# A change to a kernel

A Trainium2 kernel in raw Bass. Each change is traced through the code before it is run; then its result is given, and at the end why.

## The inputs

From the reference program:

~~~python
kernel_name = 'mk_perceiver_d1_seqx_r4_7f30c4'
~~~

The reference program's inputs, by name, type and shape:

~~~text
x: float32 [16, 64, 256]
ctx_1024: float32 [16, 1024, 256]
L0_xattn_cos: float32 [1024, 32]
L0_xattn_sin: float32 [1024, 32]
L0_xattn_ln_lat_g: float32 [256]
L0_xattn_ln_lat_b: float32 [256]
L0_xattn_ln_ctx_g: float32 [256]
L0_xattn_ln_ctx_b: float32 [256]
L0_xattn_Wq: float32 [256, 1024]
L0_xattn_Wkv: float32 [256, 2048]
L0_xattn_Wo: float32 [1024, 256]
L0_xattn_bo: float32 [256]
L0_attn_Wqkv: float32 [768, 256]
L0_attn_bqkv: float32 [768]
L0_attn_Wout: float32 [256, 256]
L0_attn_bout: float32 [256]
L0_attn_proj: float32 [16, 16, 64]
L0_ffn_Wg: float32 [256, 8]
L0_ffn_W1: float32 [8, 256, 1024]
L0_ffn_b1: float32 [8, 1024]
L0_ffn_W2: float32 [8, 1024, 256]
L0_ffn_b2: float32 [8, 256]
~~~

## The kernel

This version passes the check below. Parts that the changes do not touch are left out, as marked.

~~~python
from contextlib import ExitStack
import numpy as np
import concourse.bass as bass
from concourse import mybir
F32 = mybir.dt.float32
F32R = mybir.dt.float32r
U32 = mybir.dt.uint32
I32 = mybir.dt.int32
ALU = mybir.AluOpType
ACT = mybir.ActivationFunctionType
P = 128
B, N, D = 16, 64, 256
S = 1024
# ... lines 14 to 16 left out
KC = D // P
PAIRS = H // 2
ST = S // P
TOK = B * N
TT = TOK // P
# ... lines 22 to 26 left out
LOW, HIGH = float(np.exp(-CLIP)), float(np.exp(CLIP))
F = 1024
FT = F // P
E = 8
# ... lines 31 to 36 stand in the diff
APAIRS = AH // 2
WB, XB = 3, 3
def build(nc, x, ctx_1024, cos, sin, lat_g, lat_b, ctx_g, ctx_b, Wq, Wkv, Wo, bo, Wqkv, bqkv, Wout, bout, proj,
          Wg, W1, b1, W2, b2, out):
    with ExitStack() as ctx:
        def sem(name):
            return ctx.enter_context(nc.semaphore(name))
        def sb(name, shape, dt=F32, scope=ctx):
            return scope.enter_context(nc.sbuf_tensor(name, shape, dt))
        ident = sb("ident", [P, P])
        consts = sb("consts", [P, 8])
        vecs = sb("vecs", [P, 4, KC])
        bias = sb("bias", [P, 2, PAIRS])
# ... lines 50 to 64 left out
        ones = sb("ones", [P, P])
        iota = sb("iota", [P, GT])
        before = sb("before", [P, TT + 1, E])
        numbers = sb("numbers", [P, 1])
        wg = sb("wg", [P, KC, E])
# ... lines 70 to 106 left out
        lin = ctx.enter_context(ExitStack())
# ... lines 108 to 111 left out
        xfT = sb("xfT", [P, 2, D], F32, lin)
# ... lines 113 to 118 left out
        xn_all = sb("xn_all", [P, TOPK, TT, D + 2], F32, lin)
# ... lines 120 to 122 left out
        xsT = sb("xsT", [P, 2, KC, ROWS], F32, lin)
        wqkvT = sb("wqkvT", [P, KC, 3 * D], F32, lin)
        woutT = sb("woutT", [P, 2, D], F32, lin)
        feat_q = sb("feat_q", [P, 2, 4, 2, P], F32, lin)
        wo = sb("wo", [P, PAIRS, D], F32, lin)
        feat_k = sb("feat_k", [P, 2, 4, 2, P], F32, lin)
        am = sb("am", [P, 2, 2, APAIRS, N], F32, lin)
# ... lines 130 to 135 stand in the diff
        top_f = sb("top_f", [P, TT, 2], F32, lin)
# ... lines 137 to 143 stand in the diff
        of_slot = sb("of_slot", [P, TT, E], F32, lin)
        slot_of = sb("slot_of", [P, TT, TOPK, E], F32, lin)
        n_over = sb("n_over", [P, E, TOK // ROWS], F32, lin)
        n_upto = sb("n_upto", [P, E, E], F32, lin)
        group_in = sb("group_in", [P, GT, E], F32, lin)
        group_v = sb("group_v", [P, GT, E], F32, lin)
        group_r = sb("group_r", [P, GT], F32, lin)
        group_at = sb("group_at", [P, GT], I32, lin)
        group_cmp = sb("group_cmp", [P, GT, E], F32, lin)
        group_f = sb("group_f", [P, GT], F32, lin)
        group_expert = sb("group_expert", [P, GT], I32, lin)
        result_no = sb("result_no", [P, 2], U32, lin)
        w2_all = sb("w2_all", [P, E, FT, D], F32, lin)
        b2_all = sb("b2_all", [P, E, D], F32, lin)
        w1_two = sb("w1_two", [P, WB - 1, KC, F], F32, lin)
        w1 = [w1_two[:, 0], w1_two[:, 1], wo[:].rearrange("p (k a) d -> p k (a d)", k=KC)]
        xs = sb("xs", [P, XB, D + 2], F32, lin)
        gb2 = sb("gb2", [P, 2, D], F32, lin)
        ys = sb("ys", [P, 2, D], F32, lin)
        x_slots = nc.dram_tensor("x_slots", [E * TOK + ROWS, D + 2], F32, kind="Internal").ap()
        acc = nc.dram_tensor("acc", [TOK + ROWS, D], F32, kind="Internal").ap()
        bank = ctx.enter_context(nc.psum_tensor("bank", [P, 8, 512], F32))
        flat = bank[:].rearrange("p a b -> p (a b)")
        psK, psS = flat[:, 0:1024], flat[:, 1024:2048]
        psZ, psT, psZT, psO = bank[:, 4], bank[:, 5], bank[:, 6], bank[:, 7]
        heads = bank[:, 2:4].rearrange("p h (t n) -> p h t n", n=N)
        pr_by_head = pr[:].rearrange("p (t h n) -> p h t n", h=2, n=N)
        x_ld, wq_ld, wk_ld, wv_ld, wo_ld, cs_ld, vec_ld = (sem(n) for n in ("x_ld", "wq_ld", "wk_ld", "wv_ld", "wo_ld", "cs_ld", "vec_ld"))
        ctx_ld = [sem(f"ctx_ld{i}") for i in range(2)]
        vec2_ld, wout_ld, wqkv_ld, misc_ld, b2_ld, proj_ld = (sem(n) for n in ("vec2_ld", "wout_ld", "wqkv_ld", "misc_ld", "b2_ld", "proj_ld"))
        w1_ld = [sem(f"w1_ld{i}") for i in range(WB)]
        xs_ld = [sem(f"xs_ld{i}") for i in range(XB)]
# ... lines 176 to 182 stand in the diff
        lw_ps, lw_done, vec2_ps, vec2_done = sem("lw_ps"), sem("lw_done"), sem("vec2_ps"), sem("vec2_done")
        l_bn, l_stats, l_var, l_rstd, xn_done = ([sem(f"{n}{c}") for c in range(2)] for n in ("l_bn", "l_stats", "l_var", "l_rstd", "xn_done"))
        xnT_ps, xnT_done, v_ps, v_done, qk_ps, qk_done = (sem(n) for n in ("xnT_ps", "xnT_done", "v_ps", "v_done", "qk_ps", "qk_done"))
        f_ps, f_done, am_ps, am_done, c_ps, rec_done, att_done = (sem(n) for n in ("f_ps", "f_done", "am_ps", "am_done", "c_ps", "rec_done", "att_done"))
        b1_done = sem("b1_done")
        den_done, attT_ps, attT_done, w_ps, x1b_done, x2_done = (sem(n) for n in ("den_done", "attT_ps", "attT_done", "w_ps", "x1b_done", "x2_done"))
        xfT_ps, xfT_done, logit_ps, logit_done = (sem(n) for n in ("xfT_ps", "xfT_done", "logit_ps", "logit_done"))
        top_done, gap_done, gap_exp, gate_done = (sem(n) for n in ("top_done", "gap_done", "gap_exp", "gate_done"))
        pick_done, row_done, upto_done = sem("pick_done"), sem("row_done"), sem("upto_done")
        xs_ps, xsT_done, h_ps, relu_done, e_ps, gb2_done, ys_done = (
# ... lines 193 to 208 left out
        y_ps, y_done, out_st, bo_ld, x2_ld, xbo_done = (sem(n) for n in ("y_ps", "y_done", "out_st", "bo_ld", "x2_ld", "xbo_done"))
# ... lines 210 to 214 left out
        def expert_of(eng, g):
            return eng.value_load(group_expert[0:1, g:g + 1], min_val=0, max_val=E - 1)
        def place(j):
# ... lines 218 to 223 stand in the diff
            return bank[:, 6 + c if g == PAIRS - 1 else 2 - 2 * (g % 2) + c, :]
        block = ctx.enter_context(nc.Block())
        @block.sync
        def _(sp):
# ... lines 228 to 272 left out
            for j in range(STEPS):
# ... lines 274 to 281 left out
                if j == STEPS - 7:
# ... lines 283 to 286 left out
                    sp.dma_start(bout_all[:], bout.partition_broadcast(P)).then_inc(bo_ld, 16)
                    sp.dma_start(wqkv_raw, Wqkv.rearrange("(r p) c -> p r c", p=P)).then_inc(wqkv_ld, 16)
            sp.wait_ge(o_ps, STEPS)
            def second_weights(e):
                sp.dma_start(w2_all[:, e:e + 2], W2[e:e + 2].rearrange("e (f p) d -> p e f d", p=P)).then_inc(w2_ld, 16)
            def accumulate_from(t):
                sp.wait_ge(x2_done, t + 1)
                sp.dma_start(acc[t * P:(t + 1) * P, :], raw[:, 0, t]).then_inc(acc_st, 16)
                if t == 0:
# ... lines 296 to 306 stand in the diff
            def rows_in(g):
# ... lines 308 to 325 stand in the diff
                    first_weights(g + WB)
            sp.wait_ge(ys_st, 16 * GROUPS)
            sp.dma_start(out.rearrange("b n d -> (b n) d"), acc[0:TOK, :]).then_inc(out_st, 16)
            sp.wait_ge(out_st, 16)
        @block.gpsimd
        def _(pool):
            pool.memset(ident[:], 1.0).then_inc(ident_done, 1)
            pool.wait_ge(ident_done, 1)
            pool.affine_select(out=ident[:], in_=ident[:], compare_op=ALU.is_equal, fill=0.0, base=0,
# ... lines 335 to 396 left out
            def output_bias(t):
                if t == 0:
                    pool.wait_ge(bo_ld, 32)
                pool.wait_ge(xn_done[0], t + 1)
                pool.tensor_tensor(raw[:, 0, t], raw[:, 0, t], bout_all[:], ALU.add).then_inc(x1b_done, 1)
            def scatter(t):
# ... lines 403 to 429 stand in the diff
            act.copy(vecs[:].rearrange("p v k -> p (v k)"), psZ[:, 0:4 * KC]).then_inc(vec_done, 1)
            for f, tab in enumerate((ctab, stab)):
                act.wait_ge(tab_ps, f + 1)
                act.copy(tab[:], (psK, psS)[f]).then_inc(tab_done, 1)
            act.wait_ge(vec_done, 1)
            for t in range(TT):
                act.wait_ge(latT_ps, t + 1)
                for k in range(KC):
                    last = act.activation(latT[:, k, t * P:(t + 1) * P], (psZT if t % 2 else psO)[:, k * P:(k + 1) * P], ACT.Identity,
                                          bias=vecs[:, 1, k:k + 1], scale=vecs[:, 0, k:k + 1])
# ... lines 440 to 511 left out
            def keys_queries(t):
                act.wait_ge(qk_ps, t + 1)
                for r in range(4):
                    last = act.activation(qkT[:, t % 2, r], bank[:, 7, r * P:(r + 1) * P], ACT.Identity, bias=vecs2[:, E * FT + r:E * FT + r + 1])
                last.then_inc(qk_done, 1)
            def features(t):
                act.wait_ge(f_ps, t + 1)
                for x_, to in enumerate((feat_q, feat_k)):
# ... lines 520 to 563 stand in the diff
                dve.memset(consts[:, c:c + 1], v)
            dve.memset(x_hi[:, :, :, D:D + 2].bitcast(F32), 1.0)
            dve.memset(rz[:], 0.0).then_inc(consts_done, 1)
            dve.wait_ge(cs_ld, 32)
            for f in range(2):
                for r in range(4):
                    o = crep[:, f, :, r * HALF:(r + 1) * HALF]
                    last = dve.tensor_scalar(o, cs_raw[:, f], -1.0 if f == 1 and r % 2 == 1 else 1.0, None, ALU.mult)
# ... lines 572 to 661 left out
            def normalise(c, t):
                dve.wait_ge(l_rstd[c], t + 1)
                dve.wait_ge(l_stats[c], t + 1)
                if c == 0 and t >= 2:
                    dve.wait_ge(xnT_ps, t - 1)
                for to in (xn_all[:, 0, t, 0:D], xn_all[:, 1, t, 0:D]) if c else (xn[:, t % 2],):
                    dve.tensor_scalar(to, raw[:, 0, t], mom[:, c, t, 0:1], rsd[:, c, t:t + 1], ALU.subtract, ALU.mult).then_inc(xn_done[c], 1)
# ... lines 669 to 673 left out
            def values(t):
                if t == 0:
                    dve.wait_ge(misc_ld, 32)
                    dve.wait_ge(vbd_ones, 2)
                dve.wait_ge(v_ps, t + 1)
                for b in range(2):
                    rows, at = slice(b * N, (b + 1) * N), b * (AD + 1)
                    last = dve.tensor_tensor(vbd[rows, t % 2, :, at:at + AD], bank[rows, 6, 0:D].rearrange("p (h d) -> p h d", h=AH),
                                             v_bias[rows, :].rearrange("p (h d) -> p h d", h=AH), ALU.add)
                last.then_inc(v_done, 1)
            def masked(t):
                dve.wait_ge(am_ps, t + 1)
                for h in range(2):
                    dve.tensor_tensor(am[:, t % 2, h], bank[:, h].rearrange("p (g c) -> p g c", g=APAIRS),
                                      mask[:].unsqueeze(1).to_broadcast([P, APAIRS, N]), ALU.mult).then_inc(am_done, 1)
            def result(t):
                i = t % 2
                dve.wait_ge(c_ps, t + 1)
                cv = bank[:, 2, 0:APAIRS * 2 * (AD + 1)].rearrange("p (g b d) -> p g b d", g=APAIRS, b=2)
                dve.tensor_scalar(rec[:, i, 0], cv[:, :, :, AD], 1e-6, None, ALU.add).then_inc(den_done, 1)
                dve.wait_ge(den_done, t + 1)
                dve.reciprocal(rec[:, i, 1], rec[:, i, 0]).then_inc(rec_done, 1)
                dve.wait_ge(rec_done, t + 1)
                if t >= 2:
                    dve.wait_ge(attT_ps, t - 1)
                dve.tensor_tensor(att[:, i].rearrange("p b (g d) -> p g b d", g=APAIRS), cv[:, :, :, 0:AD],
                                  rec[:, i, 1].unsqueeze(3).to_broadcast([P, APAIRS, 2, AD]), ALU.mult).then_inc(att_done, 1)
            def residual(t):
                dve.wait_ge(w_ps, t + 1)
                dve.wait_ge(x1b_done, t + 1)
                dve.tensor_tensor(raw[:, 0, t], bank[:, 6, 0:D], raw[:, 0, t], ALU.add).then_inc(x2_done, 1)
                dve.wait_ge(x2_done, t + 1)
# ... lines 706 to 712 stand in the diff
                dve.tensor_tensor(gate[:, 0, t:t + 1], top[:, t, 1:2], top[:, t, 0:1], ALU.subtract).then_inc(gap_done, 1)
                dve.max_index(top_at[:, t], top[:, t], logit[:, t]).then_inc(top_done, 1)
                dve.wait_ge(top_done, 3 * t + 2)
                dve.tensor_copy(top_f[:, t], top_at[:, t, 0:2]).then_inc(top_done, 1)
                dve.wait_ge(top_done, 3 * t + 3)
                for k in range(TOPK):
                    dve.tensor_scalar(pick[:, k, t], iota[:, 0:E], top_f[:, t, k:k + 1], None, ALU.is_equal).then_inc(pick_done, 1)
# ... lines 720 to 722 left out
                if t >= 1:
                    dve.wait_ge(prefix_done, t)
                dve.tensor_tensor(before[:, t + 1], before[:, t], picked[:, t], ALU.add).then_inc(prefix_done, 1)
            def gates(t):
                dve.wait_ge(gap_exp, t + 1)
                dve.tensor_scalar(gate[:, 0, t:t + 1], gate[:, 1, t:t + 1], 1.0, None, ALU.add).then_inc(gate_done, 1)
                dve.wait_ge(gate_done, 2 * t + 1)
                dve.reciprocal(xn_all[:, 0, t, D + 1:D + 2], gate[:, 0, t:t + 1]).then_inc(gate_done, 1)
# ... lines 731 to 738 stand in the diff
                dve.tensor_tensor(slot_of[:, t], pick[:, :, t], of_slot[:, t].unsqueeze(1).to_broadcast([P, TOPK, E]), ALU.mult).then_inc(slot_step, 1)
                dve.wait_ge(slot_step, 3 * t + 2)
                dve.tensor_reduce(slot_f[:, :, t], slot_of[:, t], mybir.AxisListType.X, ALU.add).then_inc(slot_step, 1)
                dve.wait_ge(slot_step, 3 * t + 3)
                dve.tensor_copy(slot[:, :, t], slot_f[:, :, t]).then_inc(slot_done, 1)
            def constants():
# ... lines 745 to 748 left out
                dve.wait_ge(mask_done, 4)
                dve.wait_ge(lin_consts, 1)
                dve.tensor_tensor(upto[:], iota[:, 0:E].unsqueeze(2).to_broadcast([P, E, E]), iota[:, 0:E].unsqueeze(1).to_broadcast([P, E, E]),
# ... lines 752 to 757 stand in the diff
            for j in range(STEPS):
                step(j)
                if STEPS - 5 <= j <= STEPS - 2:
                    dve.wait_ge(bo_ld, 32)
                    dve.wait_ge(x2_ld, 16)
                    for t in range(2 * (j - STEPS + 5), 2 * (j - STEPS + 6)):
                        dve.tensor_tensor(raw[:, 0, t], raw[:, 0, t], bo_all[:], ALU.add).then_inc(xbo_done, 1)
            dve.wait_ge(xbo_done, TT)
            projected(0)
            normalise(0, 0)
# ... lines 768 to 831 stand in the diff
                dve.tensor_copy(result_no[:, g % 2:g % 2 + 1], xs[:, g % XB, D:D + 1]).then_inc(no_done, 1)
            def second_bias(g):
                if g == 0:
                    dve.wait_ge(b2_ld, 16)
                e = expert_of(dve, g)
                dve.tensor_scalar(gb2[:, g % 2], b2_all[:, bass.ds(e, 1)].rearrange("p o d -> p (o d)"), xs[:, g % XB, D + 1:D + 2], None, ALU.mult).then_inc(gb2_done, 1)
# ... lines 838 to 847 stand in the diff
                    rows_turned(g + 1)
                weighted_rows(g)
        @block.tensor
        def _(pe):
            pe.wait_ge(ident_done, 2)
            pe.wait_ge(vec_ld, 64)
            pe.transpose(psZ[:, 0:4 * KC], vec_rows[:], ident[0:4 * KC, 0:4 * KC]).then_inc(vec_ps, 1)
# ... lines 855 to 1008 left out
                if j == STEPS:
                    turn(0)
            def keys_queries(t):
# ... lines 1012 to 1019 stand in the diff
                last.then_inc(qk_ps, 1)
            def values(t):
                if t == 1:
# ... lines 1023 to 1030 stand in the diff
            def features(t):
                if t == 0:
                    pe.wait_ge(vec2_done, 1)
                    pe.wait_ge(y_done, 2)
# ... lines 1035 to 1037 left out
                pe.wait_ge(qk_done, t + 1)
# ... lines 1039 to 1043 left out
            def products(t):
                pe.wait_ge(f_done, 2 * (t + 1))
                for g in range(APAIRS):
                    for b in range(2):
                        for h in range(2):
                            rows, cols = slice(h * AM, (h + 1) * AM), slice(b * N, (b + 1) * N)
                            last = pe.matmul(bank[cols, h, g * N:(g + 1) * N], feat_k[rows, t % 2, g % 4, g // 4, cols], feat_q[rows, t % 2, g % 4, g // 4, cols],
                                             start=True, stop=True)
                last.then_inc(am_ps, 1)
            def weighted(t):
                w = 2 * (AD + 1)
                pe.wait_ge(v_done, t + 1)
                pe.wait_ge(am_done, 2 * (t + 1))
                for g in range(APAIRS):
                    for h in range(2):
                        last = pe.matmul(bank[h * N:(h + 1) * N, 2, g * w:(g + 1) * w], am[:, t % 2, h, g], vbd[:, t % 2, 2 * g + h], start=True, stop=True)
                last.then_inc(c_ps, 1)
            def turn_att(t):
                pe.wait_ge(att_done, t + 1)
                for b in range(2):
                    last = pe.transpose(bank[:, 5, b * P:(b + 1) * P], att[:, t % 2, b], ident[:])
                last.then_inc(attT_ps, 1)
            def project(t):
                pe.wait_ge(attT_done, t + 1)
# ... lines 1068 to 1074 stand in the diff
                last.then_inc(w_ps, 1)
# ... lines 1076 to 1164 stand in the diff
_OUTS = [((16, 64, 256), 'float32')]
def kernel(**inputs):
    import numpy as _np
# ... lines 1168 to 1183 left out
~~~

## The check

Each version is built for the chip and then run in the instruction-level simulator with its race detector on. The run must end, and the outputs must be finite and agree with the reference within bounds. A version can fail by a data race, a semaphore race, a deadlock, NaN or inf, wrong values, a read of memory that it has not written, or a refusal by the build. The simulator fills memory that was never written with NaN and refuses most reads of bytes that still belong to an earlier tile.

## Change 1, to the kernel above

~~~diff
--- before.py
+++ after.py
@@ -31,6 +31,9 @@
 TOPK = 2
 ROWS = P
 GROUPS = (TOPK * TOK + E * (ROWS - 1)) // ROWS
+EARLY_TILES = 5
+EARLY = -(-(TOPK * EARLY_TILES * P - E * (ROWS - 1)) // ROWS)
+LATE = GROUPS - EARLY
 GT = GROUPS + 1
 AH, AD, AM = 16, 16, 64
 CH = TOK // 2
@@ -130,6 +133,7 @@
         b1_now = sb("b1_now", [P, 2, FT], F32, lin)
         upto = sb("upto", [P, E, E], F32, lin)
         group_steps = sb("group_steps", [P, TOK // ROWS], F32, lin)
+        group_full = sb("group_full", [P, TOK // ROWS], F32, lin)
         logit = sb("logit", [P, TT, E], F32, lin)
         top = sb("top", [P, TT, 8], F32, lin)
         top_at = sb("top_at", [P, TT, 8], U32, lin)
@@ -137,7 +141,7 @@
         gate = sb("gate", [P, 4, TT], F32, lin)
         pick = sb("pick", [P, 2, TT, E], F32, lin)
         picked = sb("picked", [P, TT, E], F32, lin)
-        n_exp = sb("n_exp", [P, 3, E], F32, lin)
+        n_exp = sb("n_exp", [P, 6, E], F32, lin)
         slot_f = sb("slot_f", [P, TOPK, TT], F32, lin)
         slot = sb("slot", [P, TOPK, TT], I32, lin)
         slot_0 = sb("slot_0", [P, E], F32, lin)
@@ -176,7 +180,7 @@
         w2_ld, acc_st, ys_st = sem("w2_ld"), sem("acc_st"), sem("ys_st")
         fill_done, fill_st, scattered, prefix_done, rank_ps, count_done, slot_done, group_done, chosen = (
             sem(n) for n in ("fill_done", "fill_st", "scattered", "prefix_done", "rank_ps", "count_done", "slot_done", "group_done", "chosen"))
-        slot_step, total_ps = sem("slot_step"), sem("total_ps")
+        slot_step, early_ps, total_ps = sem("slot_step"), sem("early_ps"), sem("total_ps")
         no_done = sem("no_done")
         lin_consts, feat_w_zero, mask_done = sem("lin_consts"), sem("feat_w_zero"), sem("mask_done")
         vbd_zero, vbd_ones = sem("vbd_zero"), sem("vbd_ones")
@@ -218,6 +222,8 @@
             return (j // PAIRS) % 2, j % PAIRS
         def hT(g, f):
             return raw[:, 1, g % 2 * 4 + f // 2, f % 2 * ROWS:(f % 2 + 1) * ROWS]
+        def h_bank(g, f):
+            return bank[:, (0, 1, 3)[(g * FT // 2 + f // 2) % 3], f % 2 * ROWS:(f % 2 + 1) * ROWS]
         def y_bank(t):
             return bank[:, (2, 3)[t] if t < 2 else 4, 0:D]
         def q_bank(g, c):
@@ -296,11 +302,10 @@
                     sp.dma_start(acc[TOK:, :], raw[:, 0, t]).then_inc(acc_st, 16)
             for e in range(0, E, 2):
                 second_weights(e)
-            for t in range(TT):
+            for t in range(TT - 2):
                 accumulate_from(t)
-                if t == TT - 3:
-                    sp.wait_ge(y_ps, TT)
-                    sp.dma_start(b2_all[:], b2.partition_broadcast(P)).then_inc(b2_ld, 16)
+            sp.wait_ge(y_ps, TT)
+            sp.dma_start(b2_all[:], b2.partition_broadcast(P)).then_inc(b2_ld, 16)
             def first_weights(g):
                 e = expert_of(sp, g)
                 sp.dma_start(w1[g % WB], W1[bass.ds(e, 1)].rearrange("o (k p) f -> p (o k) f", p=P)).then_inc(w1_ld[g % WB], 16)
@@ -308,18 +313,23 @@
                 at = sp.value_load(group_at[0:1, g:g + 1], min_val=0, max_val=E * TOK)
                 sp.dma_start(xs[:, g % XB], x_slots[bass.ds(at, ROWS), :]).then_inc(xs_ld[g % XB], 16)
             sp.wait_ge(group_done, 1)
-            first_weights(0)
-            first_weights(1)
+            for g in range(EARLY):
+                first_weights(g)
             sp.wait_ge(group_done, 2)
+            sp.wait_ge(scattered, 16 * TOPK * EARLY_TILES)
+            for g in range(EARLY):
+                rows_in(g)
+            for t in range(TT - 2, TT):
+                accumulate_from(t)
+            sp.wait_ge(group_done, 3)
+            sp.wait_ge(h_ps, FT // 2)
+            first_weights(EARLY)
+            sp.wait_ge(group_done, 4)
             sp.wait_ge(scattered, 16 * TOPK * TT)
-            rows_in(0)
-            rows_in(1)
-            first_weights(2)
-            for g in range(GROUPS):
+            for g in range(1, GROUPS):
                 if g + 2 < GROUPS:
-                    if g >= 1:
-                        sp.wait_ge(ys_done, g)
-                        sp.wait_ge(no_done, g)
+                    sp.wait_ge(ys_done, g)
+                    sp.wait_ge(no_done, g)
                     rows_in(g + 2)
                 if g + WB < GROUPS:
                     sp.wait_ge(h_ps, FT // 2 * (g + 1))
@@ -403,27 +413,34 @@
                 if t == 0:
                     pool.wait_ge(fill_st, 16 * (STEPS + 1))
                 pool.wait_ge(slot_done, t + 1)
+                if t == EARLY_TILES:
+                    for g in range(EARLY):
+                        pool.wait_ge(xs_ld[g], 16)
                 for k in range(TOPK):
                     pool.indirect_dma_start(x_slots, bass.IndirectOffsetOnAxis(ap=slot[:, k, t:t + 1], axis=0), xn_all[:, k, t], None).then_inc(scattered, 16)
             moment_scale(0, 0)
             output_bias(0)
             moment_scale(0, 1)
-            for s in range(TT + 3):
-                if 0 <= s - 3:
-                    scatter(s - 3)
-                if 0 <= s - 1 < TT:
+            for s in range(TT + 1):
+                if 0 <= s - 1:
                     moment_scale(1, s - 1)
+                if 0 <= s - 2:
+                    scatter(s - 2)
                 if s + 2 < TT:
                     moment_scale(0, s + 2)
                 if s + 1 < TT:
                     output_bias(s + 1)
-            pool.wait_ge(acc_st, 16 * (TT + 1))
-            for g in range(GROUPS):
+            def add_rows(g):
                 pool.wait_ge(ys_done, g + 1)
                 if g >= 1:
                     pool.wait_ge(ys_st, 16 * g)
                 pool.indirect_dma_start(acc, bass.IndirectOffsetOnAxis(ap=result_no[:, g % 2:g % 2 + 1], axis=0), ys[:, g % 2], None,
                                         compute_op=ALU.add).then_inc(ys_st, 16)
+            pool.wait_ge(acc_st, 16 * (TT + 1))
+            add_rows(0)
+            scatter(TT - 1)
+            for g in range(1, GROUPS):
+                add_rows(g)
         @block.scalar
         def _(act):
             act.wait_ge(vec_ps, 1)
@@ -520,44 +537,58 @@
                     act.activation(to[:, t % 2], bank[:, 0:4, x_ * 2 * P:(x_ + 1) * 2 * P].rearrange("p r (b c) -> p r b c", b=2), ACT.Relu).then_inc(f_done, 1)
             def attention_turned(t):
                 act.wait_ge(attT_ps, t + 1)
+                if t:
+                    act.wait_ge(xfT_ps, t)
                 act.copy(attT[:, t % 2].rearrange("p b c -> p (b c)"), bank[:, 5, 0:D]).then_inc(attT_done, 1)
             def input_turned(t):
                 act.wait_ge(xfT_ps, t + 1)
-                act.copy(xfT[:, t % 2], bank[:, 5, 0:D]).then_inc(xfT_done, 1)
+                act.copy(xfT[:, t % 2], bank[:, 5, D:2 * D]).then_inc(xfT_done, 1)
             def gap_turned(t):
                 act.wait_ge(gap_done, t + 1)
                 act.activation(gate[:, 1, t:t + 1], gate[:, 0, t:t + 1], ACT.Exp).then_inc(gap_exp, 1)
-            for s in range(TT + 3):
-                if s < TT:
-                    keys_queries(s)
-                if 0 <= s - 3:
-                    gap_turned(s - 3)
-                if 0 <= s - 1 < TT:
+            for s in range(TT):
+                keys_queries(s)
+                if 0 <= s - 1:
                     attention_turned(s - 1)
-                if s < TT:
-                    features(s)
-                if 0 <= s - 2 < TT:
+                if 0 <= s - 2:
                     input_turned(s - 2)
+                    gap_turned(s - 2)
+                features(s)
                 if s + 1 < TT:
                     turned(s + 1)
             def bias_of(g):
                 e = expert_of(act, g)
                 act.copy(b1_now[:, g % 2], vecs2[:, bass.ds(e * FT, FT)]).then_inc(b1_done, 1)
+            def hidden(g, first, end):
+                if first == 0:
+                    act.wait_ge(b1_done, g + 1)
+                    if g >= 2:
+                        act.wait_ge(e_ps, g - 1)
+                for f in range(first, end):
+                    if f % 2 == 0:
+                        act.wait_ge(h_ps, FT // 2 * g + f // 2 + 1)
+                    act.activation(hT(g, f), h_bank(g, f), ACT.Relu, bias=b1_now[:, g % 2, f:f + 1]).then_inc(relu_done, 1)
+            attention_turned(TT - 1)
+            input_turned(TT - 2)
             act.wait_ge(group_done, 1)
             bias_of(0)
-            for g in range(GROUPS):
+            gap_turned(TT - 2)
+            hidden(0, 0, FT // 2)
+            hidden(0, FT // 2, FT)
+            bias_of(1)
+            input_turned(TT - 1)
+            hidden(1, 0, FT // 2)
+            gap_turned(TT - 1)
+            hidden(1, FT // 2, FT)
+            act.wait_ge(relu_done, FT)
+            bias_of(2)
+            for g in range(2, GROUPS):
                 if g + 1 < GROUPS:
-                    if g >= 1:
-                        act.wait_ge(relu_done, FT * g)
+                    if g == EARLY - 1:
+                        act.wait_ge(group_done, 3)
+                    act.wait_ge(relu_done, FT * g)
                     bias_of(g + 1)
-                act.wait_ge(b1_done, g + 1)
-                if g >= 2:
-                    act.wait_ge(e_ps, g - 1)
-                for f in range(FT):
-                    if f % 2 == 0:
-                        act.wait_ge(h_ps, FT // 2 * g + f // 2 + 1)
-                    act.activation(hT(g, f), bank[:, f // 2, f % 2 * ROWS:(f % 2 + 1) * ROWS], ACT.Relu,
-                                   bias=b1_now[:, g % 2, f:f + 1]).then_inc(relu_done, 1)
+                hidden(g, 0, FT)
         @block.vector
         def _(dve):
             for c, v in ((2, -0.5), (3, EPS)):
@@ -706,7 +737,7 @@
                 moments(1, t)
             def gating(t):
                 dve.wait_ge(logit_ps, t + 1)
-                dve.tensor_copy(logit[:, t], bank[:, 6, 0:E]).then_inc(logit_done, 1)
+                dve.tensor_copy(logit[:, t], bank[:, 7, 0:E]).then_inc(logit_done, 1)
                 dve.wait_ge(logit_done, t + 1)
                 dve.max(top[:, t], logit[:, t]).then_inc(top_done, 1)
                 dve.wait_ge(top_done, 3 * t + 1)
@@ -731,8 +762,7 @@
                 dve.wait_ge(gate_done, 2 * t + 2)
                 dve.tensor_tensor(xn_all[:, 1, t, D + 1:D + 2], gate[:, 1, t:t + 1], xn_all[:, 0, t, D + 1:D + 2], ALU.mult).then_inc(row_done, 1)
             def slots(t):
-                if t < TT - 1:
-                    gates(t)
+                gates(t)
                 dve.wait_ge(rank_ps, t + 1)
                 dve.tensor_tensor(of_slot[:, t], bank[:, 7, 0:E], slot_0[:], ALU.add).then_inc(slot_step, 1)
                 dve.wait_ge(slot_step, 3 * t + 1)
@@ -752,6 +782,7 @@
                                   ALU.is_ge).then_inc(upto_done, 1)
                 dve.tensor_scalar(slot_0[:], iota[:, 0:E], float(TOK), -1.0, ALU.mult, ALU.add)
                 dve.tensor_scalar(group_steps[:], iota[:, 0:TOK // ROWS], float(ROWS), None, ALU.mult)
+                dve.tensor_scalar(group_full[:], iota[:, 0:TOK // ROWS], float(ROWS), float(ROWS), ALU.mult, ALU.add)
                 for k in range(TOPK):
                     dve.scalar_tensor_tensor(out=xn_all[:, k, :, D], in0=iota[:, 0:TT], scalar=float(P), in1=numbers[:].to_broadcast([P, TT]),
                                              op0=ALU.mult, op1=ALU.add)
@@ -768,64 +799,77 @@
             step(STEPS)
             projected(1)
             constants()
-            for s in range(TT + 3):
-                if 0 <= s - 1 < TT:
+            def group_experts(rows_of, thresholds, op, first, n, done, early=None):
+                k = TOK // ROWS
+                ranks = iota[:, 0:n].unsqueeze(2).to_broadcast([P, n, E])
+                dve.tensor_tensor(n_over[:], rows_of.unsqueeze(2).to_broadcast([P, E, k]), thresholds[:].unsqueeze(1).to_broadcast([P, E, k]),
+                                  op).then_inc(count_done, 1)
+                dve.wait_ge(count_done, done + 1)
+                dve.tensor_reduce(n_exp[:, 0], n_over[:], mybir.AxisListType.X, ALU.add).then_inc(count_done, 1)
+                dve.wait_ge(count_done, done + 2)
+                if early is not None:
+                    dve.tensor_tensor(n_exp[:, 0], n_exp[:, 0], early, ALU.add).then_inc(count_done, 1)
+                    done += 1
+                    dve.wait_ge(count_done, done + 2)
+                dve.tensor_tensor(n_upto[:], n_exp[:, 0].unsqueeze(1).to_broadcast([P, E, E]), upto[:], ALU.mult).then_inc(count_done, 1)
+                dve.wait_ge(count_done, done + 3)
+                dve.tensor_reduce(n_exp[:, 1], n_upto[:], mybir.AxisListType.X, ALU.add).then_inc(count_done, 1)
+                dve.wait_ge(count_done, done + 4)
+                dve.tensor_tensor(group_cmp[:, 0:n], ranks, n_exp[:, 1].unsqueeze(1).to_broadcast([P, n, E]), ALU.is_ge).then_inc(count_done, 1)
+                dve.tensor_tensor(n_exp[:, 2], n_exp[:, 1], n_exp[:, 0], ALU.subtract).then_inc(count_done, 1)
+                dve.wait_ge(count_done, done + 5)
+                dve.tensor_reduce(group_f[:, 0:n], group_cmp[:, 0:n], mybir.AxisListType.X, ALU.add).then_inc(count_done, 1)
+                dve.wait_ge(count_done, done + 7)
+                dve.tensor_scalar(group_expert[:, first:first + n], group_f[:, 0:n], float(E - 1), None, ALU.min).then_inc(group_done, 1)
+            def group_rows(first, n, done, early=None):
+                ranks = iota[:, 0:n].unsqueeze(2).to_broadcast([P, n, E])
+                dve.tensor_tensor(group_in[:, 0:n], ranks, n_exp[:, 2].unsqueeze(1).to_broadcast([P, n, E]), ALU.is_ge).then_inc(count_done, 1)
+                dve.wait_ge(count_done, done + 1)
+                dve.tensor_tensor(group_in[:, 0:n], group_in[:, 0:n], group_cmp[:, 0:n], ALU.subtract).then_inc(count_done, 1)
+                if early is not None:
+                    dve.tensor_tensor(n_exp[:, 2], n_exp[:, 2], early, ALU.add).then_inc(count_done, 1)
+                    done += 1
+                    dve.wait_ge(count_done, done + 2)
+                dve.scalar_tensor_tensor(out=n_exp[:, 3], in0=n_exp[:, 2], scalar=-float(ROWS), in1=slot_0[:], op0=ALU.mult, op1=ALU.add).then_inc(count_done, 1)
+                dve.tensor_scalar(group_r[:, 0:n], iota[:, 0:n], float(ROWS), 1.0 - E * TOK, ALU.mult, ALU.add).then_inc(count_done, 1)
+                dve.wait_ge(count_done, done + 4)
+                dve.tensor_tensor(group_v[:, 0:n], group_r[:, 0:n].unsqueeze(2).to_broadcast([P, n, E]),
+                                  n_exp[:, 3].unsqueeze(1).to_broadcast([P, n, E]), ALU.add).then_inc(count_done, 1)
+                dve.wait_ge(count_done, done + 5)
+                dve.tensor_tensor(group_v[:, 0:n], group_v[:, 0:n], group_in[:, 0:n], ALU.mult).then_inc(count_done, 1)
+                dve.wait_ge(count_done, done + 6)
+                dve.tensor_reduce(group_r[:, 0:n], group_v[:, 0:n], mybir.AxisListType.X, ALU.add).then_inc(count_done, 1)
+                dve.wait_ge(count_done, done + 7)
+                dve.tensor_scalar(group_at[:, first:first + n], group_r[:, 0:n], float(E * TOK), None, ALU.add).then_inc(group_done, 1)
+            def early_groups():
+                dve.wait_ge(early_ps, 1)
+                group_experts(bank[:, 4, 0:E], group_full, ALU.is_ge, 0, EARLY, 0)
+                group_rows(0, EARLY, 7)
+                dve.tensor_scalar(n_exp[:, 4], n_exp[:, 1], float(EARLY), None, ALU.min).then_inc(count_done, 1)
+                dve.wait_ge(count_done, 15)
+                dve.scalar_tensor_tensor(out=n_exp[:, 5], in0=n_exp[:, 2], scalar=float(EARLY), in1=n_exp[:, 4], op0=ALU.min, op1=ALU.subtract).then_inc(count_done, 1)
+            for s in range(TT):
+                if 0 <= s - 1:
                     result(s - 1)
-                if 0 <= s - 3:
-                    gating(s - 3)
-                if s < TT:
-                    values(s)
-                if 0 <= s - 3 < TT - 1:
-                    slots(s - 3)
-                if 0 <= s - 1 < TT:
+                values(s)
+                if 0 <= s - 2:
+                    gating(s - 2)
+                if 0 <= s - 1:
                     residual(s - 1)
+                if 0 <= s - 2:
+                    slots(s - 2)
                 if s + 1 < TT:
                     normalise(0, s + 1)
-                if s < TT:
-                    masked(s)
-                if 0 <= s - 1 < TT:
+                masked(s)
+                if s == EARLY_TILES + 1:
+                    early_groups()
+                if 0 <= s - 1:
                     normalise(1, s - 1)
                 if s + 2 < TT:
                     projected(s + 2)
-            dve.wait_ge(top_done, 3 * TT)
-            dve.wait_ge(total_ps, 1)
-            rows_of = bank[:, 3, 0:E]
-            n = TOK // ROWS
-            dve.tensor_tensor(n_over[:], rows_of.unsqueeze(2).to_broadcast([P, E, n]), group_steps[:].unsqueeze(1).to_broadcast([P, E, n]),
-                              ALU.is_gt).then_inc(count_done, 1)
-            dve.wait_ge(count_done, 1)
-            dve.tensor_reduce(n_exp[:, 0], n_over[:], mybir.AxisListType.X, ALU.add).then_inc(count_done, 1)
-            dve.wait_ge(count_done, 2)
-            dve.tensor_tensor(n_upto[:], n_exp[:, 0].unsqueeze(1).to_broadcast([P, E, E]), upto[:], ALU.mult).then_inc(count_done, 1)
-            dve.wait_ge(count_done, 3)
-            dve.tensor_reduce(n_exp[:, 1], n_upto[:], mybir.AxisListType.X, ALU.add).then_inc(count_done, 1)
-            dve.wait_ge(count_done, 4)
-            ranks = iota[:].unsqueeze(2).to_broadcast([P, GT, E])
-            dve.tensor_tensor(group_cmp[:], ranks, n_exp[:, 1].unsqueeze(1).to_broadcast([P, GT, E]), ALU.is_ge).then_inc(count_done, 1)
-            dve.tensor_tensor(n_exp[:, 2], n_exp[:, 1], n_exp[:, 0], ALU.subtract).then_inc(count_done, 1)
-            dve.wait_ge(count_done, 5)
-            dve.tensor_reduce(group_f[:], group_cmp[:], mybir.AxisListType.X, ALU.add).then_inc(count_done, 1)
-            dve.wait_ge(count_done, 7)
-            dve.tensor_scalar(group_expert[:], group_f[:], float(E - 1), None, ALU.min).then_inc(group_done, 1)
-            gates(TT - 1)
-            slots(TT - 1)
-            dve.tensor_tensor(group_in[:], ranks, n_exp[:, 2].unsqueeze(1).to_broadcast([P, GT, E]), ALU.is_ge).then_inc(count_done, 1)
-            dve.wait_ge(count_done, 8)
-            dve.tensor_tensor(group_in[:], group_in[:], group_cmp[:], ALU.subtract).then_inc(count_done, 1)
-            dve.scalar_tensor_tensor(out=n_exp[:, 2], in0=n_exp[:, 2], scalar=-float(ROWS), in1=slot_0[:], op0=ALU.mult, op1=ALU.add).then_inc(count_done, 1)
-            dve.tensor_scalar(group_r[:], iota[:], float(ROWS), 1.0 - E * TOK, ALU.mult, ALU.add).then_inc(count_done, 1)
-            dve.wait_ge(count_done, 11)
-            dve.tensor_tensor(group_v[:], group_r[:].unsqueeze(2).to_broadcast([P, GT, E]), n_exp[:, 2].unsqueeze(1).to_broadcast([P, GT, E]),
-                              ALU.add).then_inc(count_done, 1)
-            dve.wait_ge(count_done, 12)
-            dve.tensor_tensor(group_v[:], group_v[:], group_in[:], ALU.mult).then_inc(count_done, 1)
-            dve.wait_ge(count_done, 13)
-            dve.tensor_reduce(group_r[:], group_v[:], mybir.AxisListType.X, ALU.add).then_inc(count_done, 1)
-            dve.wait_ge(count_done, 14)
-            dve.tensor_scalar(group_at[:], group_r[:], float(E * TOK), None, ALU.add).then_inc(group_done, 1)
             def rows_turned(g):
                 dve.wait_ge(xs_ps, g + 1)
-                dve.tensor_copy(xsT[:, g % 2], bank[:, 6 + g % 2, 0:D].rearrange("p (k c) -> p k c", k=KC)).then_inc(xsT_done, 1)
+                dve.tensor_copy(xsT[:, g % 2], bank[:, 2, 0:D].rearrange("p (k c) -> p k c", k=KC)).then_inc(xsT_done, 1)
             def numbers_of(g):
                 if g >= 2:
                     dve.wait_ge(ys_st, 16 * (g - 1))
@@ -838,10 +882,32 @@
             def weighted_rows(g):
                 dve.wait_ge(gb2_done, g + 1)
                 dve.wait_ge(e_ps, g + 1)
-                dve.scalar_tensor_tensor(out=ys[:, g % 2], in0=bank[:, 4 + g % 2, 0:D], scalar=xs[:, g % XB, D + 1:D + 2], in1=gb2[:, g % 2],
+                dve.scalar_tensor_tensor(out=ys[:, g % 2], in0=bank[:, 4, 0:D], scalar=xs[:, g % XB, D + 1:D + 2], in1=gb2[:, g % 2],
                                          op0=ALU.mult, op1=ALU.add).then_inc(ys_done, 1)
+            result(TT - 1)
             rows_turned(0)
-            for g in range(GROUPS):
+            gating(TT - 2)
+            residual(TT - 1)
+            slots(TT - 2)
+            normalise(1, TT - 1)
+            second_bias(0)
+            numbers_of(0)
+            rows_turned(1)
+            weighted_rows(0)
+            gating(TT - 1)
+            second_bias(1)
+            numbers_of(1)
+            rows_turned(2)
+            slots(TT - 1)
+            dve.wait_ge(total_ps, 1)
+            group_experts(bank[:, 7, E:2 * E], group_steps, ALU.is_gt, EARLY, LATE, 16, n_exp[:, 5])
+            group_rows(EARLY, LATE, 24, n_exp[:, 5])
+            weighted_rows(1)
+            second_bias(2)
+            numbers_of(2)
+            weighted_rows(2)
+            rows_turned(3)
+            for g in range(3, GROUPS):
                 second_bias(g)
                 numbers_of(g)
                 if g + 1 < GROUPS:
@@ -1012,8 +1078,8 @@
                 pe.wait_ge(xnT_done, t + 1)
                 if t == 0:
                     pe.wait_ge(o_done, STEPS)
-                if t >= 4:
-                    pe.wait_ge(slot_step, 3 * (t - 4) + 1)
+                if t >= 3:
+                    pe.wait_ge(slot_step, 3 * (t - 3) + 1)
                 for r in range(4):
                     for k in range(KC):
                         last = pe.matmul(bank[:, 7, r * P:(r + 1) * P], wqkvT[:, k, r * P:(r + 1) * P], xnT[:, t % 2, k], start=(k == 0), stop=(k == KC - 1))
@@ -1023,8 +1089,6 @@
                     pe.wait_ge(v_done, 1)
                 if t >= 2:
                     pe.wait_ge(x2_done, t - 1)
-                if t >= 3:
-                    pe.wait_ge(logit_done, t - 2)
                 for k in range(KC):
                     last = pe.matmul(bank[:, 6, 0:D], xnT[:, t % 2, k], wqkvT[:, k, 2 * D:3 * D], start=(k == 0), stop=(k == KC - 1))
                 last.then_inc(v_ps, 1)
@@ -1068,7 +1132,7 @@
                 if t < TT - 1:
                     pe.wait_ge(v_done, t + 2)
                 else:
-                    pe.wait_ge(logit_done, t - 1)
+                    pe.wait_ge(x2_done, t)
                 for h in range(2):
                     for b in range(2):
                         last = pe.matmul(bank[b * N:(b + 1) * N, 6, 0:D], attT[:, t % 2, b, h * N:(h + 1) * N], woutT[:, h], start=(h == 0), stop=(h == 1))
@@ -1076,89 +1140,110 @@
             def turn_input(t):
                 pe.wait_ge(xn_done[1], 2 * t + 1)
                 for k in range(KC):
-                    last = pe.transpose(bank[:, 5, k * P:(k + 1) * P], xn_all[:, 0, t, k * P:(k + 1) * P], ident[:])
+                    last = pe.transpose(bank[:, 5, D + k * P:D + (k + 1) * P], xn_all[:, 0, t, k * P:(k + 1) * P], ident[:])
                 last.then_inc(xfT_ps, 1)
             def logits(t):
                 pe.wait_ge(xfT_done, t + 1)
-                if t < TT - 1:
-                    pe.wait_ge(x2_done, t + 2)
-                else:
-                    pe.wait_ge(logit_done, t)
+                if t + 2 < TT:
+                    pe.wait_ge(qk_done, t + 3)
+                if t:
+                    pe.wait_ge(slot_step, 3 * (t - 1) + 1)
                 for k in range(KC):
-                    last = pe.matmul(bank[:, 6, 0:E], xfT[:, t % 2, k * P:(k + 1) * P], wg[:, k], start=(k == 0), stop=(k == KC - 1))
+                    last = pe.matmul(bank[:, 7, 0:E], xfT[:, t % 2, k * P:(k + 1) * P], wg[:, k], start=(k == 0), stop=(k == KC - 1))
                 last.then_inc(logit_ps, 1)
             def rank(t):
                 pe.wait_ge(chosen, t + 1)
-                if t + 3 < TT:
-                    pe.wait_ge(qk_done, t + 4)
                 if t:
                     pe.wait_ge(prefix_done, t)
-                    pe.wait_ge(slot_step, 3 * (t - 1) + 1)
                 pe.matmul(bank[:, 7, 0:E], square[:], picked[:, t], start=True, stop=False, skip_group_check=True)
                 pe.matmul(bank[:, 7, 0:E], ones[:], before[:, t], start=False, stop=True, skip_group_check=True).then_inc(rank_ps, 1)
-            for s in range(TT + 2):
-                if s < TT:
-                    keys_queries(s)
-                    values(s)
-                if 0 <= s - 1 < TT:
+            for s in range(TT):
+                keys_queries(s)
+                values(s)
+                if 0 <= s - 1:
                     turn_att(s - 1)
+                if 0 <= s - 2:
+                    turn_input(s - 2)
                 if s + 2 < TT:
                     project_heads(s + 2, 0, 4)
-                if 0 <= s - 3:
-                    rank(s - 3)
-                if s < TT:
-                    features(s)
-                if 0 <= s - 1 < TT:
+                if 0 <= s - 2:
+                    logits(s - 2)
+                features(s)
+                if 0 <= s - 1:
                     project(s - 1)
+                if 0 <= s - 2:
+                    rank(s - 2)
+                if s == EARLY_TILES + 1:
+                    pe.wait_ge(y_done, TT)
+                    pe.wait_ge(prefix_done, EARLY_TILES)
+                    pe.matmul(bank[:, 4, 0:E], ones[:], before[:, EARLY_TILES], start=True, stop=True).then_inc(early_ps, 1)
                 if s + 2 < TT:
                     project_heads(s + 2, 4, 6)
-                if 0 <= s - 2 < TT:
-                    turn_input(s - 2)
-                if s < TT:
-                    products(s)
+                products(s)
                 if s + 2 < TT:
                     project_heads(s + 2, 6, PAIRS)
-                if 0 <= s - 2 < TT:
-                    logits(s - 2)
                 if s + 1 < TT:
                     turn(s + 1)
-                if s < TT:
-                    weighted(s)
-            pe.wait_ge(prefix_done, TT)
-            pe.matmul(bank[:, 3, 0:E], ones[:], before[:, TT], start=True, stop=True).then_inc(total_ps, 1)
-            rank(TT - 1)
+                weighted(s)
             def rows_turned(g):
                 pe.wait_ge(xs_ld[g % XB], 16 * (g // XB + 1))
-                if g >= 2:
-                    pe.wait_ge(xsT_done, g - 1)
+                if g:
+                    pe.wait_ge(xsT_done, g)
                 for k in range(KC):
-                    last = pe.transpose(bank[:, 6 + g % 2, k * P:(k + 1) * P], xs[:, g % XB, k * P:(k + 1) * P], ident[:])
+                    last = pe.transpose(bank[:, 2, k * P:(k + 1) * P], xs[:, g % XB, k * P:(k + 1) * P], ident[:])
                 last.then_inc(xs_ps, 1)
-            pe.wait_ge(group_done, 1)
-            pe.wait_ge(slot_done, TT)
-            rows_turned(0)
-            pe.wait_ge(w2_ld, 16 * E // 2)
-            for g in range(GROUPS):
-                e = expert_of(pe, g)
-                pe.wait_ge(w1_ld[g % WB], 16 * (g // WB + 1))
-                pe.wait_ge(xsT_done, g + 1)
-                for f in range(FT):
-                    if g and f % 2 == 0:
-                        pe.wait_ge(relu_done, FT * (g - 1) + f + 2)
+            def hidden(g, first, end):
+                if first == 0:
+                    pe.wait_ge(w1_ld[g % WB], 16 * (g // WB + 1))
+                    pe.wait_ge(xsT_done, g + 1)
+                for f in range(first, end):
+                    if f % 2 == 0 and g * FT + f >= 6:
+                        pe.wait_ge(relu_done, g * FT + f - 4)
                     for k in range(KC):
-                        last = pe.matmul(bank[:, f // 2, f % 2 * ROWS:(f % 2 + 1) * ROWS], w1[g % WB][:, k, f * P:(f + 1) * P], xsT[:, g % 2, k],
-                                         start=(k == 0), stop=(k == KC - 1))
+                        last = pe.matmul(h_bank(g, f), w1[g % WB][:, k, f * P:(f + 1) * P], xsT[:, g % 2, k], start=(k == 0), stop=(k == KC - 1))
                     if f % 2 == 1:
                         last.then_inc(h_ps, 1)
+            def rows_out(g):
+                e = expert_of(pe, g)
+                if g == 0:
+                    pe.wait_ge(w2_ld, 16 * E // 2)
+                    pe.wait_ge(count_done, 1)
+                else:
+                    pe.wait_ge(ys_done, g)
+                for f in range(FT):
+                    pe.wait_ge(relu_done, FT * g + f + 1)
+                    last = pe.matmul(bank[:, 4, 0:D], hT(g, f), w2_all[:, bass.ds(e, 1), f].rearrange("p o d -> p (o d)"),
+                                     start=(f == 0), stop=(f == FT - 1))
+                last.then_inc(e_ps, 1)
+            turn_att(TT - 1)
+            turn_input(TT - 2)
+            pe.wait_ge(group_done, 2)
+            rows_turned(0)
+            logits(TT - 2)
+            hidden(0, 0, FT // 2)
+            project(TT - 1)
+            rank(TT - 2)
+            hidden(0, FT // 2, FT)
+            rows_turned(1)
+            rows_out(0)
+            turn_input(TT - 1)
+            hidden(1, 0, FT // 2)
+            logits(TT - 1)
+            hidden(1, FT // 2, FT)
+            rows_turned(2)
+            rank(TT - 1)
+            pe.wait_ge(prefix_done, TT)
+            pe.matmul(bank[:, 7, E:2 * E], ones[:], before[:, TT], start=True, stop=True).then_inc(total_ps, 1)
+            rows_out(1)
+            hidden(2, 0, FT)
+            rows_out(2)
+            pe.wait_ge(group_done, 4)
+            rows_turned(3)
+            for g in range(EARLY, GROUPS):
+                hidden(g, 0, FT)
                 if g + 1 < GROUPS:
                     rows_turned(g + 1)
-                if g >= 2:
-                    pe.wait_ge(ys_done, g - 1)
-                for f in range(FT):
-                    pe.wait_ge(relu_done, FT * g + f + 1)
-                    last = pe.matmul(bank[:, 4 + g % 2, 0:D], hT(g, f), w2_all[:, bass.ds(e, 1), f].rearrange("p o d -> p (o d)"),
-                                     start=(f == 0), stop=(f == FT - 1))
-                last.then_inc(e_ps, 1)
+                rows_out(g)
 _INS = ['x', 'ctx_1024', 'L0_xattn_cos', 'L0_xattn_sin', 'L0_xattn_ln_lat_g', 'L0_xattn_ln_lat_b', 'L0_xattn_ln_ctx_g',
         'L0_xattn_ln_ctx_b', 'L0_xattn_Wq', 'L0_xattn_Wkv', 'L0_xattn_Wo', 'L0_xattn_bo', 'L0_attn_Wqkv', 'L0_attn_bqkv',
         'L0_attn_Wout', 'L0_attn_bout', 'L0_attn_proj', 'L0_ffn_Wg', 'L0_ffn_W1', 'L0_ffn_b1', 'L0_ffn_W2', 'L0_ffn_b2']
~~~

### Trace

1. Hunks in order.
- Constants `EARLY_TILES`, `EARLY`, `LATE`.
- New tile `group_full`; `n_exp` grows to six rows.
- New semaphore `early_ps`.
- `h_bank` rotates over banks 0, 1, 3.
- Sync: early weights and rows before the last two accumulators; late loads behind `group_done` 3 and 4.
- GpSimd: scatter(5) waits for `xs_ld`; scatter(7) falls after `add_rows(0)`.
- ScalarE: `xfT` moves to bank 5, columns D:2D; tail interleaved.
- VectorE: logits from bank 7; group arithmetic split in two; rows from bank 2; results from bank 4.
- TensorE: waits moved; early count in bank 4; late total in bank 7, columns E:2E; tail interleaved.

2. Constants. GROUPS = (2048 + 1016)//128 = 23. EARLY = -(-264//128) = 3, so LATE = 20 and GT = 24. Five tiles give 1280 assignments; eight experts leave at most 1016 rows outside full groups, so at least 264 rows, hence 3 full groups, exist. EARLY equals WB and XB.

3. Are the split group formulas right? Early thresholds are 128, 256, ..., with `is_ge`, giving floor(n/128). `n_exp[5] = min(start, 3) - min(end, 3)` is minus the early groups used by each expert. The late count adds it to the ceiling count, and the late start adds it too, so the first late row skips the used groups. `group_in` reads the unadjusted `n_exp[2]`, and a wait for its count precedes the adjustment. The late slice 3:23 fits GT. The values hold.

4. `count_done` by hand. Early experts end at 7, early rows at 14, the two extra operations at 16. Late, done = 16: compare 17, reduce 18, adjust 19, product 20, reduce 21, compare and subtract 22 and 23, reduce 24. Late rows: 25, subtract 26, adjust 27, then 28, 29, 30, 31, 32. Each wait names the right producer or a later one.

5. DRAM `x_slots`: can scatter(5) meet the early row reads? `scattered` reaches exactly 160 after tile 4; Sync waits for 160, then loads three groups. GpSimd at t = 5 waits for `xs_ld[0..2]` at 16. Late reads wait for 256 after `group_done` 4. `acc` additions wait for `acc_st` 144. All ordered.

6. Bank 5. At s, TensorE issues `turn_att(s-1)`, then `turn_input(s-2)`; ScalarE's attention copy waits `xfT_ps` to s-1, so both writes precede both reads. `logits(s-2)` waits `xfT_done` s-1 before the next stage's `turn_att`. The tail pair (7, 6) follows the same rule. The bank used by `turn` lies in left-out lines, so nothing is concluded about it.

7. Bank 7 in the loop. `logits(t)` waits `qk_done` t+3 and `slot_step` 3(t-1)+1. `rank(t)` waits `chosen`, which follows the logit copy. `keys_queries(t)` waits `slot_step` 3(t-3)+1. For t = 5: 7, the read in slots(2). Bank 6 now holds only values and projections, with the `x2_done` and `v_done` waits retained. Every reader is closed before the next writer here.

8. Banks 4, 2 and hidden banks. The early count waits `y_done` 8; `rows_out(0)` waits `count_done` 1, the read of that count; later ones wait `ys_done` g. Bank 2 waits `att_done` 8 through `turn_att(7)`, then `xsT_done` g. Hidden pair p waits `relu_done` 2p-4, which covers pair p-3: g = 1, f = 0 waits 4, the last pair at g = 22 waits 178. These agree.

9. Deadlock in the tail? VectorE's `rows_turned(0)` needs `xs_ps` 1, which needs Sync's early load, `group_done` 2 and scatter(4). None needs later VectorE work. `gating(6)` follows TensorE `logits(6)`. `residual(7)` follows `project(7)`. `weighted_rows(0)` follows `rows_out(0)`. `gating(7)` needs `logits(7)`, issued after half of hidden(1). ScalarE's gap(7) follows that half; TensorE's f = 6 needs only `relu_done` 10, already met there. `numbers_of(2)` needs `add_rows(0)`, which needs accumulators 6 and 7, issued by Sync before any late wait. No cycle.

10. The late total. TensorE: `rank(TT - 1)` writes `bank[:, 7, 0:E]` and increments `rank_ps` to 8; next come `pe.wait_ge(prefix_done, TT)` and a matmul into `bank[:, 7, E:2 * E]`. VectorE in slots(7) waits `rank_ps` 8 and reads `bank[:, 7, 0:E]`, incrementing `slot_step` to 22. Does the total wait for that read? `prefix_done` 8 comes from `gating(7)`, which VectorE issues before `slots(TT - 1)`. Nothing on TensorE between rank(7) and the total names `slot_step`, `slot_done` or a later VectorE count.

11. So after `rank_ps` 8, the VectorE read and the TensorE write in bank 7, on the same partitions, have no order either way. Their columns are disjoint, 0:8 against 8:16, and the rank is complete, so the start flag harms no sum. The Trainium skill's PSUM page says that two engines in one bank and quadrant collide even at disjoint columns, and that guarding goes by bank. The old code put the total in bank 3, away from the rank in bank 7. Timing may separate the two, since VectorE copies rows and computes gates first, but no wait requires it.

12. Remaining places. `xsT` reuse is closed by TensorE's in-order matmuls before `xs_ps`. `rows_in(3)` waits `ys_done` 1 and `no_done` 1. `bias_of(3)` waits `group_done` 3; TensorE's expert loads from 3 on wait 4. `ys[0]` is reused after `ys_st` 16. The new tiles add about 128 bytes per partition.

13. Weighing. Arithmetic, counts and tail order close. One open place remains: the total in bank 7 against the last slot read, with no ordering semaphore. A detector that treats a bank as the unit would report it; one that goes by bytes, or by actual overlap, could miss it. The forecast is a data race of the PSUM bank kind, with real room for a pass.

Verdict before the run: it fails with a data race (chance of passing: 42 in 100).

### Result

The version failed with a data race.

~~~text
PsumBankConflict: PSUM bank conflict (core 0): DVE READ(bank) and the earlier PE WRITE(bank) both use PSUM bank 7, partitions 0-31, and nothing orders them: the earlier instruction is PE instruction #10658 and engine DVE is only synchronized with PE instructions through #10657.
Prior Instruction I-22433 :  PE Matmult wait:S[prefix_done]>=8 out=[dt.float32@bank_set+3592:[[4096, 128], [1, 8]]] in=[dt.float32@before_set+64:[[72, 128], [1, 8]], dt.float32@ones_set:[[128, 128], [1, 128]]] start_tensor_calc=True stop_tensor_calc=True tile_size=(128, 128) tile_position=(0, 0)  update:S[total_ps]++1
Current Instruction I-9507 : DVE TensorTensor wait:S[rank_ps]>=8 out=[dt.float32@of_slot_set+56:[[64, 128], [1, 8]]] in=[dt.float32@bank_set+3584:[[4096, 128], [1, 8]], dt.float32@slot_0_set:[[8, 128], [1, 8]]] op=AluOpType.add  update:S[slot_step]++1
~~~

## Trying a fix

Steps 10 and 11 found this. The PE write waiting for `prefix_done` 8 is the total at byte 3592; the DVE read waiting for `rank_ps` 8 is in `slots(TT - 1)`. The total needs `slot_step` 22, which that read increments; `prefix_done` stays for `before[:, TT]`.

~~~diff
--- before.py
+++ after.py
@@ -1234,4 +1234,5 @@
             rank(TT - 1)
             pe.wait_ge(prefix_done, TT)
+            pe.wait_ge(slot_step, 3 * (TT - 1) + 1)
             pe.matmul(bank[:, 7, E:2 * E], ones[:], before[:, TT], start=True, stop=True).then_inc(total_ps, 1)
             rows_out(1)
~~~

`slot_step` reaches 22 only after the last rank read, so bank 7 passes from DVE to PE in order. No cycle arises: before that read VectorE needs `xs_ps` 3, `e_ps` 1, `gap_exp` 8 and `rank_ps` 8, all fed by TensorE work issued before the new wait, and its `total_ps` wait comes later. The late groups may still hide a second fault, since the run stopped before them, but their printed counts agree. A pass is likely. Chance of passing: 82 in 100.

The patched version passed the check.

The passing run confirms the missing order; the patched version was not run on a chip. It cures the fault, and in TensorE's program order `rows_out(1)` and `hidden(2, 0, FT)` now wait behind the slot read as the total does. Untested, and by the printed lines only, bank 6 after `x2_done` TT could also hold the total. The try says "the total at byte 3592"; 3592 is a float32 element offset, 8 past bank 7's start at 7 * 512 = 3584.

## Why change 1 failed

Two engines that use one PSUM bank in the same 32-partition quadrant need an order between them, even at disjoint columns; the checker's message applies that rule. Before the change the total went to bank 3, away from the rank in bank 7.

A chip is exposed too: the PSUM page of the Trainium skill says such accesses raise `PSUM_COLLISION` and corrupt reads when they overlap in time. Whether they overlap on a chip is not run.

The trace in hindsight. The forecast was right. Steps 10 and 11 decided it, and they hold: they name the pair that the message prints. The recounts agree too: `relu_done` 22 * 8 + 6 - 4 = 178, `count_done` ending at 32, and 32 + 96 = 128 bytes per partition. The result settles the doubt in step 13: the checker takes the bank and partitions as its unit and asks for an order between the two accesses. The patched version's pass agrees with the closures in steps 3 to 9 for the simulator, step 9's tail order included, now with one more wait in it. Step 6 rightly left the bank of `turn` open, since its lines are left out.

To carry over. When a change moves a matmul output into spare columns of a PSUM bank that another engine reads, check that the waits order the write against every other engine's access to that bank in the same 32-partition quadrants, disjoint columns included. A matmul issued after the one whose semaphore releases the reader is not covered by that semaphore.
